# Two picked tiles in each of the first eleven chunks, with all their work done ahead of the main loop, and a new spacing of later double picks

A Trainium2 kernel in raw Bass, reviewed for correctness before it was run.

## The reference

~~~python
import numpy as np
import jax
import jax.numpy as jnp
def _softmax(x, axis=-1):
    return jax.nn.softmax(x, axis=axis)
def _gelu(x):
    return jax.nn.gelu(x, approximate=True)
def _silu(x):
    return jax.nn.silu(x)
def _sigmoid(x):
    return jax.nn.sigmoid(x)
def _layernorm(x, axis=-1, eps=1e-05):
    m = jnp.mean(x, axis=axis, keepdims=True)
    v = jnp.var(x, axis=axis, keepdims=True)
    return (x - m) / jnp.sqrt(v + eps)
def _scatter_add(tgt, idx, src, axis=0):
    return tgt.at[idx].add(src)
def _segment_sum(src, seg, n):
    return jax.ops.segment_sum(src, seg, n)
kernel_name = 'mk_gnn_preln_d1_gnn_r8_2806d4'
def setup_inputs(seed: int=0):
    np.random.seed(seed)
    _w = jnp.asarray
    def _rec_inputs():
        import jax
        import jax.numpy as jnp
        _gk = jax.random.key(seed)
        x = -0.000202 + 1 * jax.random.normal(jax.random.fold_in(_gk, 1), (12500, 64), jnp.float32)
        src = jax.random.randint(jax.random.fold_in(_gk, 2), (400000,), 0, 12500, jnp.int32)
        dst = jax.random.randint(jax.random.fold_in(_gk, 3), (400000,), 0, 12500, jnp.int32)
        _o = jnp.argsort(dst, stable=True)
        src = src[_o]
        dst = dst[_o]
        return (x, src, dst)
    x, src, dst = _rec_inputs()
    def _L0_gnn_setup():
        import jax, jax.numpy as jnp
        import numpy as np
        N_NODES = 12500
        N_EDGES = 200000
        IN_CH = 64
        OUT_CH = 64
        key = jax.random.key(seed)
        k1, k2, k3, k4 = jax.random.split(key, 4)
        x = jax.random.normal(k1, (N_NODES, IN_CH), dtype=jnp.float32)
        edge_index = jax.random.randint(k2, (2, N_EDGES), 0, N_NODES, dtype=jnp.int64)
        W1 = jax.random.normal(k3, (2 * IN_CH, OUT_CH), dtype=jnp.float32) * (1.0 / np.sqrt(2 * IN_CH))
        b1 = jnp.zeros((OUT_CH,), dtype=jnp.float32)
        W2 = jax.random.normal(k4, (OUT_CH, OUT_CH), dtype=jnp.float32) * (1.0 / np.sqrt(OUT_CH))
        b2 = jnp.zeros((OUT_CH,), dtype=jnp.float32)
        return {'x': x, 'edge_index': edge_index, 'W1': W1, 'b1': b1, 'W2': W2, 'b2': b2}
    _L0_gnn_all = _L0_gnn_setup()
    _L0_gnn_in = {k: v for k, v in _L0_gnn_all.items() if k in ('W1', 'b1', 'W2', 'b2')}
    del _L0_gnn_all
    return {'x': x, 'src': src, 'dst': dst, 'L0_gnn_W1': _L0_gnn_in['W1'], 'L0_gnn_b1': _L0_gnn_in['b1'], 'L0_gnn_W2': _L0_gnn_in['W2'], 'L0_gnn_b2': _L0_gnn_in['b2']}
def reference(x, src, dst, L0_gnn_W1, L0_gnn_b1, L0_gnn_W2, L0_gnn_b2):
    import jax
    import jax.numpy as jnp
    def _L0_gnn_ref(x, edge_index, W1, b1, W2, b2):
        import jax, jax.numpy as jnp
        import numpy as np
        N_NODES = 12500
        N_EDGES = 200000
        IN_CH = 64
        OUT_CH = 64
        src = edge_index[0]
        dst = edge_index[1]
        x_i = x[dst]
        x_j = x[src]
        feat = jnp.concatenate([x_i, x_j - x_i], axis=-1)
        h = jnp.maximum(feat @ W1 + b1, 0.0) @ W2 + b2
        out = jax.ops.segment_max(h, dst, num_segments=x.shape[0])
        return jnp.where(jnp.isneginf(out), 0.0, out)
    edge_index = jnp.stack([src, dst])
    h = jnp.maximum(_layernorm(x, axis=-1), 0.0)
    x = x + _L0_gnn_ref(h, edge_index, L0_gnn_W1, L0_gnn_b1, L0_gnn_W2, L0_gnn_b2)
    return x
_drawn_inputs = setup_inputs
def setup_inputs(seed=0):
    import zlib
    import numpy as np
    out = dict(_drawn_inputs(seed))
    spreads = {'L0_gnn_b1': (0.0, 0.1), 'L0_gnn_b2': (0.0, 0.1)}
    factors = {}
    for name, (base, spread) in spreads.items():
        noise = np.random.default_rng([zlib.crc32(name.encode()), seed]).standard_normal(out[name].shape)
        drawn = base * np.exp(spread * noise) if base else spread * noise
        out[name] = jnp.asarray(drawn.astype(out[name].dtype))
    for name, factor in factors.items():
        out[name] = (out[name] * factor).astype(out[name].dtype)
    return out
~~~

## The kernel before

This version passed the check below.

Parts that the change does not touch are left out, as marked.

~~~python
from contextlib import ExitStack
import concourse.bass as bass
from concourse import mybir
F32 = mybir.dt.float32
BF16 = mybir.dt.bfloat16
FP16 = mybir.dt.float16
I32 = mybir.dt.int32
U8 = mybir.dt.uint8
ALU = mybir.AluOpType
ACT = mybir.ActivationFunctionType
AX_X = mybir.AxisListType.X
FLT_MAX = 3.4028234663852886e38
EPS = 1e-5
P = 128
def edge_conv(nc, x, src, dst, W1, b1, W2, b2, out):
    N, C = x.shape
    E = src.shape[0]
    TILES = E // P
    CHUNK = 10
    RING = 21
    CHUNKS = TILES // CHUNK
    TAIL = TILES - CHUNKS * CHUNK
    assert E == P * TILES and 0 < TAIL <= 8 and TAIL % 2 == 1
    W = CHUNK * C
    GROUP = 8
    GROUPS = (CHUNK + GROUP - 1) // GROUP
    NP = 125
    NJ = N // NP
    SPARE = 96
    SPRAY = 112
    assert NP * NJ == N
    PIECES, PJ = 5, NJ // 5
    BLOCK = 160
    SAMPLES = E // BLOCK
    SCOLS = SAMPLES // NP
    SHALF = SCOLS // 2
    TO_WHOLE = 1.5 * (1 << 23)
    assert SCOLS * NP == SAMPLES
    BLK_RING = 28
    BATCH = 10
    SEARCHES = NJ + 1
    AE_RING = 3
    ZW = 2500
    ZEROS = TILES * C // ZW
    assert ZEROS * ZW == TILES * C
    ZQ = 4
    assert ZEROS % ZQ == 0
    assert E + P * NJ < 1 << 24
    OCTET = 8
    PAGES = -(-N // (OCTET * P))
    PARTS = 3
    QUARTER = 32
    assert N - (PAGES - 1) * OCTET * P <= OCTET * QUARTER and PARTS * QUARTER <= P
    KEYS_AHEAD, MATCH_AHEAD, PICK_AHEAD, CHOOSE_AHEAD = 5, 4, 3, 2
    FREE = 2
    PRESET_AT = 5
    PREFIX = 17
    FIRST_PICK = PICK_AHEAD
    PICKS_MOST = 2
    TWICE_FROM, TWICE_EVERY = 40, 13
    def picks_in(c):
        if not FIRST_PICK <= c < CHUNKS:
            return 0
        return 2 if c >= TWICE_FROM and (c - TWICE_FROM) % TWICE_EVERY == 0 else 1
    def picks_below(c):
        return sum(picks_in(d) for d in range(c))
    def picks_of(c):
        return [(picks_below(c) + i, i) for i in range(picks_in(c))]
    def picked_tile(i):
        return CHUNK - 1 - i
    def helped_tile(c):
        return CHUNK - 1 - picks_in(c)
    KEY_RING = 3
    HELP_EVERY, HELP_SEMS = 3, 6
    HELP_FROM, HELP_AHEAD = 24, 9
    EARLY = 2
    SP_ROWS, ACT_ROWS = 24, (20, 20, 16)
    ROW_RING = 8
    SHIFT_AHEAD = HELP_AHEAD + 5
    ROW_BYTES = C * 4
    assert HELP_FROM > RING and SP_ROWS * HELP_EVERY + sum(ACT_ROWS) == P
    assert SP_ROWS % 4 == 0 and len(ACT_ROWS) == HELP_EVERY and ROW_BYTES == 1 << 8
    def helped_late(c):
        return HELP_FROM <= c < CHUNKS and (c - HELP_FROM) % HELP_EVERY == 0
    def helped(c):
        return RING - EARLY <= c < RING or helped_late(c)
    def help_number(c):
        return c - (RING - EARLY) if c < RING else EARLY + (c - HELP_FROM) // HELP_EVERY
    def helped_chunk(n):
        return RING - EARLY + n if n < EARLY else HELP_FROM + (n - EARLY) * HELP_EVERY
    def gathered_tiles(c):
        if c == CHUNKS:
            return TAIL
        return CHUNK - picks_in(c) - helped(c)
    def gathered_count(c):
        return 16 * sum(gathered_tiles(d) for d in range(c % RING, c + 1, RING))
    BATCHED = 13
    BATCHES = -(-(CHUNKS + 1) // BATCHED)
    SRC_RING = 3
    SPLIT_AHEAD, FLAGS_AHEAD = KEYS_AHEAD + 2, 4
    MARKS = 2 * BATCHED
    assert CHUNKS % BATCHED == 0
    PAGES_FIRST = PAGES // 2 + 1
    with ExitStack() as ctx:
        def sb(name, shape, dt=F32):
            return ctx.enter_context(nc.sbuf_tensor(name, shape, dt))
        def psum(name, shape, dt=F32):
            return ctx.enter_context(nc.psum_tensor(name, shape, dt))
        def sem(name):
            return ctx.enter_context(nc.semaphore(name))
        a_table = nc.dram_tensor("a_table", [N, C], F32).ap()
        b_table = nc.dram_tensor("b_table", [N, C], F32).ap()
        edge_rows = nc.dram_tensor("a_edges", [E + P * NJ, C], F32).ap()
        state_rows = nc.dram_tensor("states", [E + 1, C], F32).ap()
        a_edges, states = edge_rows[0:E, :], state_rows[0:E, :]
        rows = sb("rows", [P, RING, W])
        a_fill = sb("a_fill", [P, AE_RING, W])
        state = sb("state", [P, 2, W])
        zt = sb("zt", [P, GROUPS, 512])
        src_idx = sb("src_idx", [P, SRC_RING, BATCHED, CHUNK], I32)
        same = sb("same", [P, TILES])
        keep = sb("keep", [P, 2, 2, BATCHED * CHUNK])
        dst_all = sb("dst_all", [P, TILES + 1], I32)
        shared = sb("shared", [P, PAGES * PARTS * OCTET * C // 2])
        xs = shared[:, 0:NJ * C].rearrange("p (j c) -> p j c", c=C)
        table = shared[:, :].bitcast(BF16).rearrange("p (g t w) -> p g t w", t=PARTS, w=OCTET * C)
        zero_rows = rows[:, PREFIX:RING, :].rearrange("p s w -> p (s w)")[:, 0:ZW]
        page = a_fill[:, :, :].rearrange("p s w -> p (s w)")[:, 0:2 * OCTET * C].rearrange(
            "p (s w) -> p s w", s=2)
        a_rows = sb("a_rows", [P, NJ, C])
# ... lines 131 to 177 left out
        first_dst = sb("first_dst", [P, 1], I32)
        page_i = sb("page_i", [P, PAGES], I32)
        ident_h = sb("ident_h", [P, P], FP16)
        ones_h = sb("ones_h", [P, P], FP16)
# ... lines 182 to 185 left out
        KEY_WORDS = KEY_RING * PAGES * P // 2
# ... lines 187 to 288 left out
        ROW_PARTS = ((0, SPRAY), (SPRAY, NP))
# ... lines 290 to 301 left out
        def _(sp):
# ... lines 303 to 318 left out
            def load_row_idx(d):
                t = d * CHUNK + helped_tile(d)
                n = help_number(d)
                sp.dma_start(row_at[0:1, n % ROW_RING, :], src_lanes[:, t:t + 1].rearrange("p o -> o p"),
                             allow_slow_non_contiguous=True).then_inc(row_idx_loaded[n % 2], 16)
            for n in range(EARLY + 2):
                load_row_idx(helped_chunk(n))
# ... lines 326 to 345 left out
            sp.wait_ge(a_scattered, 16 * NJ)
            sp.wait_ge(page_part, PAGES * PARTS)
            for c in range(CHUNKS + 1):
                if c % BATCHED == 1 and SRC_RING <= c // BATCHED + 2 < BATCHES:
                    q = c // BATCHED + 2
                    over = (q - SRC_RING) * BATCHED + BATCHED - 1
                    sp.wait_ge(gathered[over % RING], gathered_count(over))
                    sp.wait_ge(keys_split, q - SRC_RING + 1)
                    load_src(q)
                tiles = CHUNK if c < CHUNKS else TAIL
# ... lines 356 to 361 left out
                if helped_late(d) and d >= HELP_FROM:
# ... lines 363 to 365 left out
                    help_rows(d, part * SP_ROWS, SP_ROWS)
            sp.wait_ge(picked, picks_below(CHUNKS) + FREE)
            sp.wait_ge(head_stored, 16)
            for a, b in ROW_PARTS:
# ... lines 370 to 377 left out
        def _(pool):
            nc.gpsimd.iota(rank_i[:, :], pattern=[[1, P + 1]], base=0, channel_multiplier=0).then_inc(pool_ranks, 1)
            nc.gpsimd.iota(page_i[:, :], pattern=[[P, PAGES]], base=0, channel_multiplier=1).then_inc(pool_ranks, 1)
            nc.gpsimd.iota(nid_i[0:NP, :], pattern=[[1, SEARCHES]], base=0, channel_multiplier=NJ).then_inc(pool_const, 1)
            nc.gpsimd.memset(ones[:, :], 1.0).then_inc(pool_step, 1)
# ... lines 383 to 435 left out
            for c in range(RING, CHUNKS + 1):
# ... lines 437 to 439 left out
                else:
                    gather_chunk(c, ends_gathered)
            pool.wait_ge(state_stored[0], 16 * (CHUNKS // 2 + 1))
            pool.wait_ge(state_stored[1], 16 * (CHUNKS // 2))
            nc.gpsimd.indirect_dma_start(
                out=head[:, :], out_offset=None, in_=state_rows, in_offset=at(lane_i, 1)).then_inc(head_loaded, 16)
# ... lines 446 to 455 left out
        def _(act):
            act.dma_start(dst_all[1:P, 0:1], dst_lanes[0:P - 1, TILES - 1:TILES],
                          allow_slow_non_contiguous=True).then_inc(dst_loaded, 16)
            counted = [0]
            def count_blocks(until):
                for j in range(counted[0], until):
# ... lines 462 to 464 left out
                    nc.scalar.activation(junk_act[0:NP, j % 2 * BLOCK:(j % 2 + 1) * BLOCK], blocks[0:NP, j % BLK_RING, :],
                                         ACT.Sign, scale=-1.0, bias=nid_half[0:NP, j:j + 1],
                                         accum_out=below[0:NP, j:j + 1]).then_inc(blk_used, 1)
                counted[0] = until
# ... lines 469 to 474 left out
            def deviation(q):
                act.wait_ge(var_ready, q + 1)
                nc.scalar.activation(stat[0:NP, q, 3, :], stat[0:NP, q, 2, :], ACT.Sqrt, scale=1.0 / C,
                                     bias=eps[0:NP, :]).then_inc(sd_ready, 1)
            def evacuate(g):
# ... lines 480 to 484 left out
                if g >= 1:
                    act.wait_ge(a_ready, g)
                    for j in range(4 * (g - 1), 4 * g):
                        last = nc.scalar.activation(xs[0:NP, j, :], ps_m[0:NP, (g - 1) % 2, (j % 4 * 2 + 1) * C:(j % 4 * 2 + 2) * C],
                                                    ACT.Copy, scale=stat[0:NP, j // PJ, 4, j % PJ:j % PJ + 1])
                    last.then_inc(b_ready, 1)
                    if 4 * g % PJ == 0:
                        q = 4 * g // PJ - 1
# ... lines 493 to 502 left out
            def load_page(g):
                first_row = g * OCTET * P
                full = min(P, (N - first_row) // OCTET)
                part = b_table[first_row:first_row + full * OCTET, :].rearrange("(l e) c -> l (e c)", e=OCTET)
                rest = (N - first_row) % OCTET if full < P else 0
                for top in range(0, PARTS * QUARTER, QUARTER) if g == PAGES - 1 else (0,):
                    act.dma_start(page[top:top + full, g % 2, :], part).then_inc(page_loaded[g % 2], 16)
                    if rest:
# ... lines 511 to 521 left out
            for g in range(2):
                load_page(g)
            count_blocks(SEARCHES)
            act.wait_ge(blk_used, SEARCHES)
            act.wait_ge(lane_idx_ready, 1)
            nc.scalar.activation(junk_act[:, 0:TILES], dst_all[:, 1:], ACT.Sign, scale=-1.0, bias=lane[:, 0:1],
                                 accum_out=lane[:, 1:2]).then_inc(first_count, 1)
            def flags(q):
                tiles = min(BATCHED * CHUNK, TILES - q * BATCHED * CHUNK)
                now = same[:, q * BATCHED * CHUNK:q * BATCHED * CHUNK + tiles]
                nc.scalar.activation(keep[:, q % 2, 0, 0:tiles], now, ACT.Relu)
                nc.scalar.activation(keep[:, q % 2, 1, 0:tiles], now, ACT.Copy, scale=FLT_MAX).then_inc(keep_ready, 1)
            def spread_keys(c):
                q, j = divmod(c, BATCHED)
                for n, i in picks_of(c):
                    act.wait_ge(keys_split, q + 1)
                    act.wait_ge(keys_turned, n - 1 + FREE)
                    nc.scalar.activation(key_diag[:, n % 2, :], ident_h[:, :], ACT.Copy,
                                         scale=key_octet[:, q % 2, 0, j, i:i + 1]).then_inc(keys_spread, 1)
            def mask(c):
                for n, i in picks_of(c):
                    act.wait_ge(picked, n + 1 + FREE)
                    act.wait_ge(octets_marked, c // BATCHED + 1)
                    act.wait_ge(chosen, n - 1 + FREE)
                    for o in range(OCTET):
                        last = nc.scalar.activation(masked[:, n % 2, o, :], ps_g[:, n % 2, o * C:(o + 1) * C], ACT.Copy,
                                                    scale=octet_is[:, c % MARKS, i, o:o + 1])
                    last.then_inc(octet_masked, 1)
            act_regs = [act.alloc_register(f"act_row{k}") for k in range(max(ACT_ROWS))]
            def help_rows(d, part):
                n = help_number(d)
                top, count = SP_ROWS * HELP_EVERY + sum(ACT_ROWS[:part]), ACT_ROWS[part]
                act.wait_ge(row_shifted, n + 1)
                act.load(act_regs[0:count], row_at[0:1, n % ROW_RING, top:top + count])
                for p in range(top, top + count):
                    fetch_row(act, act_regs[p - top], p, d).then_inc(rows_helped[n % HELP_SEMS], 16)
            def step(c, k, tiles=CHUNK):
                if (c + FLAGS_AHEAD) % BATCHED == 0 and c >= BATCHED - FLAGS_AHEAD:
                    flags((c + FLAGS_AHEAD) // BATCHED)
                if picks_in(c + KEYS_AHEAD):
                    spread_keys(c + KEYS_AHEAD)
                for g, n in groups(tiles):
                    act.wait_ge(z_turned, c * GROUPS + g + 1)
                    full = n // 2 * P
                    last = nc.scalar.activation(zt[:, g, 0:full], ps_t[:, g, 0:full], ACT.Relu)
                    if n % 2:
                        last = nc.scalar.activation(zt[0:C, g, full:full + P], ps_t[0:C, g, full:full + P], ACT.Relu)
                    last.then_inc(relu_done, 1)
                if picks_in(c + CHOOSE_AHEAD):
                    mask(c + CHOOSE_AHEAD)
                part = (c - HELP_FROM) % HELP_EVERY
                if helped_late(c + HELP_AHEAD - part):
                    help_rows(c + HELP_AHEAD - part, part)
                act.wait_ge(max_step, c * CHUNK + tiles + 1)
                act.dma_start(state_lanes[:, c * W:c * W + tiles * C], state[:, k % 2, 0:tiles * C]
                              ).then_inc(state_stored[k % 2], 16)
            for g in range(PAGES):
                page_loads = g // 2 + 1
                if g == PAGES - 1:
                    page_loads += PARTS * (1 + (N % OCTET > 0)) - 1
                act.wait_ge(page_loaded[g % 2], 16 * page_loads)
                for t in range(PARTS):
                    if t >= 1:
                        act.wait_ge(page_left, 1 + g * (PARTS - 1) + t)
                    nc.scalar.activation(table[:, g, t, :], page[:, g % 2, :], ACT.Copy).then_inc(page_part, 1)
                if g + 2 < PAGES:
                    act.wait_ge(page_part, (g + 1) * PARTS)
                    load_page(g + 2)
            act.wait_ge(page_part, PAGES * PARTS)
            for t in range(1, PARTS):
                quarter = slice(t * QUARTER, (t + 1) * QUARTER)
                nc.scalar.activation(table[quarter, PAGES - 1, 0, :], table[quarter, PAGES - 1, t, :],
                                     ACT.Copy).then_inc(table_ready, 1)
            act.wait_ge(same_ready, 1)
            flags(0)
            act.sem_inc(octet_masked, FREE)
            act.sem_inc(keys_spread, FREE)
            for c in range(-KEYS_AHEAD, 0):
                if picks_in(c + KEYS_AHEAD):
                    spread_keys(c + KEYS_AHEAD)
            for c in range(CHUNKS):
                step(c, c)
                if c == PRESET_AT:
                    act.wait_ge(weights_loaded, 64)
                    nc.scalar.activation(no_edge[:, :], b2_rows[0:1, :], ACT.Copy, scale=-1.0).then_inc(no_edge_row, 1)
                    act.wait_ge(no_edge_row, 1)
                    act.dma_start(state_rows[E:E + 1, :], no_edge[:, :]).then_inc(no_edge_set, 16)
            step(CHUNKS, CHUNKS, TAIL)
            act.wait_ge(state_stored[0], 16 * (CHUNKS // 2 + 1))
            act.wait_ge(state_stored[1], 16 * (CHUNKS // 2))
        @block.tensor
        def _(pe):
            for m in range(SCOLS):
                if m % SHALF == 0:
                    pe.wait_ge(samples_marked, m // SHALF + 1)
                nc.tensor.matmul(ps_s[0:NP, 0:SEARCHES], above[0:NP, m, 0:NP], ones_b[0:NP, :], start=m == 0, stop=False)
                last = nc.tensor.matmul(ps_s[0:NP, 0:SEARCHES], inside[0:NP, m, 0:NP], column[0:NP, m, :],
                                        start=False, stop=m == SCOLS - 1)
            last.then_inc(samples_counted, 1)
            pe.wait_ge(pool_const, 3)
            def turn_h(g):
                if 4 * g % PJ == 0:
                    pe.wait_ge(centred, 4 * g // PJ + 1)
                if g >= 2:
                    pe.wait_ge(ht_ready, g - 1)
                for a in range(2):
                    last = nc.tensor.transpose(ps_t[:, g % 2, a * NP:(a + 1) * NP],
                                               xs[0:NP, 4 * g + 2 * a:4 * g + 2 * a + 2, :].rearrange("p j c -> p (j c)"),
                                               ident[0:NP, 0:NP])
                last.then_inc(ht_ps, 1)
            def products(g):
                pe.wait_ge(ht_ready, g + 1)
                if g >= 2:
                    pe.wait_ge(a_ready, g - 1)
                    pe.wait_ge(b_ready, g - 1)
                for a in range(2):
                    last = nc.tensor.matmul(ps_m[0:NP, g % 2, a * 2 * P:(a + 1) * 2 * P], ht[:, g % 2, a * NP:(a + 1) * NP],
                                            w1_diag[:, :, :, :].rearrange("p h w n -> p (h w n)"), start=True, stop=True)
                last.then_inc(ab_ps, 1)
            pe.wait_ge(w1_ready, 4)
            for g in range(NJ // 4 + 1):
                if g < NJ // 4:
                    turn_h(g)
                if g >= 1:
                    products(g - 1)
            pe.wait_ge(blk_ready, 1)
            pe.wait_ge(diag_ready, 1)
            for f in range(2):
                last = nc.tensor.matmul(ps_s[0:C, f * P:(f + 1) * P], ones[:, 0:C], diag[:, f, :], start=True, stop=True)
            last.then_inc(caps_ps, 1)
            pe.wait_ge(w2_loaded, 32)
            pe.wait_ge(a_ready, NJ // 4)
            pe.wait_ge(b_ready, NJ // 4)
            w2_pair = w2_diag[:, :, :].rearrange("p h n -> p (h n)")
            def turn_keys(c):
                for n, i in picks_of(c):
                    pe.wait_ge(keys_spread, n + 1 + FREE)
                    pe.wait_ge(keys_matched, n - 1 + FREE)
                    nc.tensor.matmul(ps_k[n % 2], ones_h[:, :], key_diag[:, n % 2, :], start=True, stop=True).then_inc(keys_turned, 1)
            def pick(n, pages):
                half = n % 2
                if pages[0] == 0:
                    pe.wait_ge(keys_matched, n + 1 + FREE)
                    pe.wait_ge(octet_masked, n - 1 + FREE)
                for g in pages:
                    for t in range(PARTS if g < PAGES - 1 else 1):
                        last = nc.tensor.matmul(ps_g[:, half, :], key_is[:, n % KEY_RING, g, :], table[:, g, t, :],
                                                start=(g, t) == (0, 0), stop=g == PAGES - 1)
                if pages[-1] == PAGES - 1:
                    last.then_inc(picked, 1)
            def step(c, k, tiles=CHUNK):
                for g, n in groups(tiles):
                    pe.wait_ge(z_ready, c * GROUPS + g + 1)
                    for a, m in pairs(n):
                        t = g * GROUP + a
                        last = nc.tensor.transpose(ps_t[0:m * C, g, a * C:a * C + P],
                                                   rows[:, k % RING, t * C:(t + m) * C], ident[:, :])
                    last.then_inc(z_turned, 1)
                for n, i in picks_of(c + PICK_AHEAD)[:1]:
                    pick(n, range(PAGES_FIRST))
                for g, n in groups(tiles):
                    pe.wait_ge(relu_done, c * GROUPS + g + 1)
                    for a, m in pairs(n):
                        last = nc.tensor.matmul(ps_m[:, g, a * C:(a + m) * C], zt[0:m * C, g, a * C:a * C + P],
                                                w2_pair[0:m * C, 0:m * C], start=True, stop=True)
                    last.then_inc(messages, 1)
                if picks_in(c + KEYS_AHEAD):
                    turn_keys(c + KEYS_AHEAD)
                for n, i in picks_of(c + PICK_AHEAD):
                    pick(n, range(PAGES_FIRST if i == 0 else 0, PAGES))
            pe.sem_inc(picked, FREE)
            pe.sem_inc(keys_turned, FREE)
            pe.wait_ge(table_ready, PARTS - 1)
            pe.wait_ge(caps_ready, 1)
            for c in range(-KEYS_AHEAD, 0):
                if picks_in(c + KEYS_AHEAD):
                    turn_keys(c + KEYS_AHEAD)
            for c in range(CHUNKS):
                step(c, c)
            step(CHUNKS, CHUNKS, TAIL)
            pe.wait_ge(max_step, CHUNKS * CHUNK + TAIL + 1)
            nc.tensor.transpose(ps_s[0:C, P:2 * P], state[:, 0, (TAIL - 1) * C:TAIL * C], ident[:, :]).then_inc(last_turned, 1)
            pe.wait_ge(carry_ready, 1)
            nc.tensor.transpose(ps_s[:, 2 * P:2 * P + C], carry_cap[:, :], ident[0:C, 0:C]).then_inc(carry_turned, 1)
        @block.vector
        def _(dve):
            steps = [0]
            def link(instruction):
                steps[0] += 1
# ... lines 711 to 718 left out
            def nodes(values, n):
                return values[0:NP, 0:n].rearrange("p (o n) -> p o n", o=1).to_broadcast((NP, SHALF, n))
            def samples(k, h, n):
                return smp[0:NP, k, h * SHALF:(h + 1) * SHALF].rearrange("p (m o) -> p m o", o=1).to_broadcast((NP, SHALF, n))
            for h in range(2):
                now = slice(h * SHALF, (h + 1) * SHALF)
# ... lines 725 to 729 left out
                link(nc.vector.scalar_tensor_tensor(smp[0:NP, 3, now], smp[0:NP, 2, now], -float(NJ), smp[0:NP, 0, now],
                                                    ALU.mult, ALU.add))
                nc.vector.tensor_tensor(inside[0:NP, now, 0:NP], nodes(rank, NP), samples(2, h, NP), ALU.is_equal)
                nc.vector.tensor_tensor(above[0:NP, now, 0:NP], nodes(rank, NP), samples(2, h, NP), ALU.is_gt)
                nc.vector.tensor_tensor(column[0:NP, now, :], nodes(rank, SEARCHES), samples(3, h, SEARCHES),
# ... lines 735 to 739 left out
            nc.vector.memset(dst_all[0:1, 0:1], -1)
            nc.vector.memset(ones_h[:, :], 1.0)
            link(nc.vector.memset(w1_diag[:, :, :, :], 0.0))
            dve.wait_ge(pool_const, 3)
            nc.vector.tensor_scalar(nid_half[0:NP, :], nid_i[0:NP, :], -0.5, None, ALU.add).then_inc(consts_set, 1)
            dve.wait_ge(samples_counted, 1)
            link(nc.vector.tensor_scalar(blk[0:NP, :], ps_s[0:NP, 0:SEARCHES], -1.0, 0.0, ALU.add, ALU.max))
            nc.vector.tensor_copy(blk_idx[0:NP, :], blk[0:NP, :]).then_inc(blk_ready, 1)
            nc.vector.memset(page[:, :, :], 0.0).then_inc(page_left, 1)
            def piece(q):
                return xs[0:NP, q * PJ:(q + 1) * PJ, :]
            def spread(values):
                return values.rearrange("p (j o) -> p j o", o=1).to_broadcast((NP, PJ, C))
            def centre(q):
                dve.wait_ge(x_loaded[q], 32)
# ... lines 755 to 798 left out
            for g in range(NJ // 4):
                dve.wait_ge(ab_ps, g + 1)
                for j in range(4 * g, 4 * g + 4):
                    last = nc.vector.scalar_tensor_tensor(a_rows[0:NP, j, :], ps_m[0:NP, g % 2, j % 4 * 2 * C:(j % 4 * 2 + 1) * C],
                                                          stat[0:NP, j // PJ, 4, j % PJ:j % PJ + 1], b1_rows[0:NP, :],
                                                          ALU.mult, ALU.add)
                last.then_inc(a_ready, 1)
            lanes()
            dve.wait_ge(blk_used, SEARCHES)
# ... lines 808 to 824 left out
            for t in range(1, PARTS):
                quarter = page_keys[t * QUARTER:(t + 1) * QUARTER, PAGES - 1:PAGES]
                nc.vector.tensor_scalar(quarter, quarter, -float(t * QUARTER), None, ALU.add)
            nc.vector.tensor_copy(octets[:, :], rank[:, 0:OCTET]).then_inc(picks_set, 1)
            for g in range(PAGES):
                for t in range(PARTS - 1):
                    dve.wait_ge(page_part, g * PARTS + t + 1)
# ... lines 832 to 834 left out
            dve.sem_inc(max_step, 1)
            dve.sem_inc(keys_matched, FREE)
            dve.sem_inc(chosen, FREE)
            def tiles_of(c):
                return CHUNK if c < CHUNKS else TAIL
            def flag(c, kind, t):
                q, j = divmod(c, BATCHED)
                return keep[:, q % 2, kind, j * CHUNK + t:j * CHUNK + t + 1]
            def fill_ready(c):
                dve.wait_ge(a_loaded[c % AE_RING], (c // AE_RING + 1) * 16)
                dve.wait_ge(keep_ready, c // BATCHED + 1)
            def fill(c, t):
                slot = c % AE_RING
                if t == 0:
                    before = a_fill[:, (slot - 1) % AE_RING, W - C:W]
                else:
                    before = a_fill[:, slot, (t - 1) * C:t * C]
                if c * CHUNK + t > 0:
# ... lines 853 to 856 left out
            def add(c):
                dve.wait_ge(fill_step, c * CHUNK + tiles_of(c))
                if c < CHUNKS:
                    dve.wait_ge(gathered[c % RING], gathered_count(c))
                    if helped(c):
                        n = help_number(c)
                        dve.wait_ge(rows_helped[n % HELP_SEMS], 16 * P * (n // HELP_SEMS + 1))
                    if picks_in(c):
                        dve.wait_ge(chosen, picks_below(c + 1) + FREE)
                else:
                    dve.wait_ge(ends_gathered, 16 + 16 * TAIL)
                for g, n in groups(tiles_of(c)):
# ... lines 869 to 871 left out
            def maximum(c, t):
# ... lines 873 to 876 left out
                if t == 0:
                    before = state[:, 1 - half, W - C:W]
                else:
                    before = state[:, half, (t - 1) * C:t * C]
                dve.wait_ge(max_step, c * CHUNK + t + 1)
                nc.vector.scalar_tensor_tensor(state[:, half, t * C:(t + 1) * C], before,
                                               flag(c, 1, t), ps_m[:, g, r * C:(r + 1) * C],
                                               ALU.min, ALU.max).then_inc(max_step, 1)
            def split_keys(q):
                half = q % 2
                column = src_idx[:, q % SRC_RING, :, CHUNK - PICKS_MOST:CHUNK]
                dve.wait_ge(src_loaded[q % SRC_RING], (q // SRC_RING + 1) * 16)
                link(nc.vector.tensor_scalar(key_bits[:, 0, :, :], column, 3, None, ALU.logical_shift_right))
                link(nc.vector.tensor_scalar(key_bits[:, 1, :, :], column, OCTET - 1, None, ALU.bitwise_and))
                if q >= 2:
                    dve.wait_ge(keys_spread, picks_below((q - 1) * BATCHED) + FREE)
                nc.vector.tensor_copy(key_octet[:, half, :, :, :], key_bits[:, :, :, ::-1]).then_inc(keys_split, 1)
                dve.wait_ge(keys_split, q + 1)
                if q >= 2:
                    dve.wait_ge(octet_masked, picks_below((q - 1) * BATCHED) + FREE)
                marked = (P, BATCHED * PICKS_MOST, OCTET)
                nc.vector.tensor_tensor(
                    octet_is[:, half * BATCHED:(half + 1) * BATCHED, :, :].rearrange("p k i o -> p (k i) o"),
                    octets[:, :].rearrange("p (k o) -> p k o", k=1).to_broadcast(marked),
                    key_octet[:, half, 1, :, :].rearrange("p k (i o) -> p (k i) o", o=1).to_broadcast(marked),
                    ALU.is_equal).then_inc(octets_marked, 1)
            def match_keys(c):
                for n, i in picks_of(c):
                    dve.wait_ge(keys_turned, n + 1 + FREE)
                    dve.wait_ge(picked, max(n - KEY_RING + 1, 0) + FREE)
                    nc.vector.tensor_tensor(
                        key_is[:, n % KEY_RING, :, :],
                        ps_k[n % 2].rearrange("p (o e) -> p o e", o=1).to_broadcast((P, PAGES, P)),
                        page_keys[:, :].rearrange("p (g o) -> p g o", o=1).to_broadcast((P, PAGES, P)),
                        ALU.is_equal).then_inc(keys_matched, 1)
            def choose(c, n, i):
                dve.wait_ge(octet_masked, n + 1 + FREE)
                t = picked_tile(i)
                nc.vector.tensor_reduce(rows[:, c % RING, t * C:(t + 1) * C], masked[:, n % 2, :, :].rearrange("p o c -> p c o"),
                                        AX_X, ALU.add).then_inc(chosen, 1)
            split_keys(0)
            for c in range(MATCH_AHEAD):
                if picks_in(c):
                    match_keys(c)
            LEAD = 2
            def fill_all(c):
                fill_ready(c)
                for t in range(CHUNK):
                    fill(c, t)
            for s in range(ZQ):
                dve.wait_ge(zeros_stored[s], 16 * ZEROS // ZQ)
            nc.vector.memset(state[:, 1, W - C:W], -FLT_MAX).then_inc(carry_set, 1)
            dve.wait_ge(ends_gathered, 16)
            dve.wait_ge(carry_set, 1)
            fill_all(0)
            add(0)
            fill_all(1)
            for c in range(CHUNKS):
                add(c + 1)
                if (c + SPLIT_AHEAD) % BATCHED == 0 and c + SPLIT_AHEAD < CHUNKS:
                    split_keys((c + SPLIT_AHEAD) // BATCHED)
                if picks_in(c + MATCH_AHEAD):
                    match_keys(c + MATCH_AHEAD)
                if helped_late(c + SHIFT_AHEAD) and help_number(c + SHIFT_AHEAD) >= EARLY + 2:
                    shift_rows(help_number(c + SHIFT_AHEAD))
                filled = tiles_of(c + 2) if c + 2 <= CHUNKS else 0
                if filled:
                    fill_ready(c + 2)
                if c >= 2:
                    dve.wait_ge(state_stored[c % 2], c // 2 * 16)
                for t in range(CHUNK + LEAD):
                    for n, i in picks_of(c + CHOOSE_AHEAD):
                        if t == CHUNK - 2 + i * LEAD:
                            choose(c + CHOOSE_AHEAD, n, i)
                    if t < filled:
                        fill(c + 2, t)
                    if t >= LEAD:
                        maximum(c, t - LEAD)
            dve.wait_ge(state_stored[0], CHUNKS // 2 * 16)
            for t in range(TAIL):
                maximum(CHUNKS, t)
            dve.wait_ge(last_turned, 1)
            nc.vector.memset(carry[:, 0:1], -FLT_MAX)
            link(nc.vector.tensor_tensor_scan(carry[:, 1:P], caps[:, 1, 0:P - 1], ps_s[0:C, P:2 * P - 1], -FLT_MAX,
                                              ALU.min, ALU.max))
            nc.vector.tensor_tensor(carry_cap[:, :], carry[:, :], caps[:, 0, :], ALU.min).then_inc(carry_ready, 1)
            dve.wait_ge(carry_turned, 1)
            dve.wait_ge(head_loaded, 16)
            nc.vector.tensor_tensor(head_new[:, :], head[:, :], ps_s[:, 2 * P:2 * P + C], ALU.max).then_inc(head_ready, 1)
            dve.wait_ge(x_again, 32)
            for g in range(NJ // BATCH):
                dve.wait_ge(maxima[g], 16 * BATCH)
                part = a_rows[0:NP, g * BATCH:(g + 1) * BATCH, :]
                link(nc.vector.tensor_tensor(part, part, b2_rows[0:NP, :].rearrange("p (o c) -> p o c", o=1)
                                             .to_broadcast((NP, BATCH, C)), ALU.add))
                nc.vector.tensor_tensor(part, part, xs[0:NP, g * BATCH:(g + 1) * BATCH, :], ALU.add).then_inc(out_ready, 1)
_INS = ["x", "src", "dst", "L0_gnn_W1", "L0_gnn_b1", "L0_gnn_W2", "L0_gnn_b2"]
def kernel(**inputs):
# ... lines 975 to 980 left out
    for name in _INS:
        a = _np.ascontiguousarray(inputs[name])
        arrays[f"in_{name}_dram"] = a
        args.append(nc.dram_tensor(f"in_{name}_dram", a.shape, _mybir.dt.from_np(a.dtype), kind="ExternalInput").ap())
    shape = arrays["in_x_dram"].shape
    args.append(nc.dram_tensor("out_dram", shape, _mybir.dt.float32, kind="ExternalOutput").ap())
    edge_conv(nc, *args)
    r = _run(nc, [arrays], core_ids=[0])
    return r.results[0]["out_dram"]
~~~

## The change

Some source rows reach `rows` without a DMA gather: one-hot matmuls against an on-chip table pick them. The change picks two tiles in each of chunks 0 to 10, so the indirect gathers at the start of the loop have less to move. Those 22 picks run through their own pipeline across ScalarE, TensorE and VectorE before chunk 0, and the loop handles picks from chunk 11 on. Later double picks come every 12 chunks instead of every 13.

~~~diff
--- before.py
+++ after.py
@@ -54,19 +54,25 @@
     KEYS_AHEAD, MATCH_AHEAD, PICK_AHEAD, CHOOSE_AHEAD = 5, 4, 3, 2
     FREE = 2
     PRESET_AT = 5
     PREFIX = 17
-    FIRST_PICK = PICK_AHEAD
+    PICKED_FIRST = 11
     PICKS_MOST = 2
-    TWICE_FROM, TWICE_EVERY = 40, 13
+    TWICE_FROM, TWICE_EVERY = 40, 12
     def picks_in(c):
-        if not FIRST_PICK <= c < CHUNKS:
+        if c >= CHUNKS:
             return 0
+        if c < PICKED_FIRST:
+            return PICKS_MOST
         return 2 if c >= TWICE_FROM and (c - TWICE_FROM) % TWICE_EVERY == 0 else 1
     def picks_below(c):
         return sum(picks_in(d) for d in range(c))
     def picks_of(c):
         return [(picks_below(c) + i, i) for i in range(picks_in(c))]
+    FIRST_PICKS = [(c, picks_below(c) + i, i) for c in range(PICKED_FIRST) for i in range(picks_in(c))]
+    MASK_LAG = 2
+    def loop_picks(c):
+        return picks_of(c) if c >= PICKED_FIRST else []
     def picked_tile(i):
         return CHUNK - 1 - i
     def helped_tile(c):
         return CHUNK - 1 - picks_in(c)
@@ -93,15 +99,17 @@
             return TAIL
         return CHUNK - picks_in(c) - helped(c)
     def gathered_count(c):
         return 16 * sum(gathered_tiles(d) for d in range(c % RING, c + 1, RING))
+    assert KEYS_AHEAD <= PICKED_FIRST
     BATCHED = 13
     BATCHES = -(-(CHUNKS + 1) // BATCHED)
     SRC_RING = 3
     SPLIT_AHEAD, FLAGS_AHEAD = KEYS_AHEAD + 2, 4
     MARKS = 2 * BATCHED
     assert CHUNKS % BATCHED == 0
     PAGES_FIRST = PAGES // 2 + 1
+    assert PICKED_FIRST <= BATCHED
     with ExitStack() as ctx:
         def sb(name, shape, dt=F32):
             return ctx.enter_context(nc.sbuf_tensor(name, shape, dt))
         def psum(name, shape, dt=F32):
@@ -530,24 +538,22 @@
                 tiles = min(BATCHED * CHUNK, TILES - q * BATCHED * CHUNK)
                 now = same[:, q * BATCHED * CHUNK:q * BATCHED * CHUNK + tiles]
                 nc.scalar.activation(keep[:, q % 2, 0, 0:tiles], now, ACT.Relu)
                 nc.scalar.activation(keep[:, q % 2, 1, 0:tiles], now, ACT.Copy, scale=FLT_MAX).then_inc(keep_ready, 1)
-            def spread_keys(c):
+            def spread_key(c, n, i):
                 q, j = divmod(c, BATCHED)
-                for n, i in picks_of(c):
-                    act.wait_ge(keys_split, q + 1)
-                    act.wait_ge(keys_turned, n - 1 + FREE)
-                    nc.scalar.activation(key_diag[:, n % 2, :], ident_h[:, :], ACT.Copy,
-                                         scale=key_octet[:, q % 2, 0, j, i:i + 1]).then_inc(keys_spread, 1)
-            def mask(c):
-                for n, i in picks_of(c):
-                    act.wait_ge(picked, n + 1 + FREE)
-                    act.wait_ge(octets_marked, c // BATCHED + 1)
-                    act.wait_ge(chosen, n - 1 + FREE)
-                    for o in range(OCTET):
-                        last = nc.scalar.activation(masked[:, n % 2, o, :], ps_g[:, n % 2, o * C:(o + 1) * C], ACT.Copy,
-                                                    scale=octet_is[:, c % MARKS, i, o:o + 1])
-                    last.then_inc(octet_masked, 1)
+                act.wait_ge(keys_split, q + 1)
+                act.wait_ge(keys_turned, n - 1 + FREE)
+                nc.scalar.activation(key_diag[:, n % 2, :], ident_h[:, :], ACT.Copy,
+                                     scale=key_octet[:, q % 2, 0, j, i:i + 1]).then_inc(keys_spread, 1)
+            def mask(c, n, i):
+                act.wait_ge(picked, n + 1 + FREE)
+                act.wait_ge(octets_marked, c // BATCHED + 1)
+                act.wait_ge(chosen, n - 1 + FREE)
+                for o in range(OCTET):
+                    last = nc.scalar.activation(masked[:, n % 2, o, :], ps_g[:, n % 2, o * C:(o + 1) * C], ACT.Copy,
+                                                scale=octet_is[:, c % MARKS, i, o:o + 1])
+                last.then_inc(octet_masked, 1)
             act_regs = [act.alloc_register(f"act_row{k}") for k in range(max(ACT_ROWS))]
             def help_rows(d, part):
                 n = help_number(d)
                 top, count = SP_ROWS * HELP_EVERY + sum(ACT_ROWS[:part]), ACT_ROWS[part]
@@ -557,19 +563,19 @@
                     fetch_row(act, act_regs[p - top], p, d).then_inc(rows_helped[n % HELP_SEMS], 16)
             def step(c, k, tiles=CHUNK):
                 if (c + FLAGS_AHEAD) % BATCHED == 0 and c >= BATCHED - FLAGS_AHEAD:
                     flags((c + FLAGS_AHEAD) // BATCHED)
-                if picks_in(c + KEYS_AHEAD):
-                    spread_keys(c + KEYS_AHEAD)
+                for n, i in loop_picks(c + KEYS_AHEAD):
+                    spread_key(c + KEYS_AHEAD, n, i)
                 for g, n in groups(tiles):
                     act.wait_ge(z_turned, c * GROUPS + g + 1)
                     full = n // 2 * P
                     last = nc.scalar.activation(zt[:, g, 0:full], ps_t[:, g, 0:full], ACT.Relu)
                     if n % 2:
                         last = nc.scalar.activation(zt[0:C, g, full:full + P], ps_t[0:C, g, full:full + P], ACT.Relu)
                     last.then_inc(relu_done, 1)
-                if picks_in(c + CHOOSE_AHEAD):
-                    mask(c + CHOOSE_AHEAD)
+                for n, i in loop_picks(c + CHOOSE_AHEAD):
+                    mask(c + CHOOSE_AHEAD, n, i)
                 part = (c - HELP_FROM) % HELP_EVERY
                 if helped_late(c + HELP_AHEAD - part):
                     help_rows(c + HELP_AHEAD - part, part)
                 act.wait_ge(max_step, c * CHUNK + tiles + 1)
@@ -595,11 +601,13 @@
             act.wait_ge(same_ready, 1)
             flags(0)
             act.sem_inc(octet_masked, FREE)
             act.sem_inc(keys_spread, FREE)
-            for c in range(-KEYS_AHEAD, 0):
-                if picks_in(c + KEYS_AHEAD):
-                    spread_keys(c + KEYS_AHEAD)
+            for k in range(len(FIRST_PICKS) + MASK_LAG):
+                if k < len(FIRST_PICKS):
+                    spread_key(*FIRST_PICKS[k])
+                if k >= MASK_LAG:
+                    mask(*FIRST_PICKS[k - MASK_LAG])
             for c in range(CHUNKS):
                 step(c, c)
                 if c == PRESET_AT:
                     act.wait_ge(weights_loaded, 64)
@@ -652,13 +660,12 @@
             pe.wait_ge(w2_loaded, 32)
             pe.wait_ge(a_ready, NJ // 4)
             pe.wait_ge(b_ready, NJ // 4)
             w2_pair = w2_diag[:, :, :].rearrange("p h n -> p (h n)")
-            def turn_keys(c):
-                for n, i in picks_of(c):
-                    pe.wait_ge(keys_spread, n + 1 + FREE)
-                    pe.wait_ge(keys_matched, n - 1 + FREE)
-                    nc.tensor.matmul(ps_k[n % 2], ones_h[:, :], key_diag[:, n % 2, :], start=True, stop=True).then_inc(keys_turned, 1)
+            def turn_key(n):
+                pe.wait_ge(keys_spread, n + 1 + FREE)
+                pe.wait_ge(keys_matched, n - 1 + FREE)
+                nc.tensor.matmul(ps_k[n % 2], ones_h[:, :], key_diag[:, n % 2, :], start=True, stop=True).then_inc(keys_turned, 1)
             def pick(n, pages):
                 half = n % 2
                 if pages[0] == 0:
                     pe.wait_ge(keys_matched, n + 1 + FREE)
@@ -676,27 +683,29 @@
                         t = g * GROUP + a
                         last = nc.tensor.transpose(ps_t[0:m * C, g, a * C:a * C + P],
                                                    rows[:, k % RING, t * C:(t + m) * C], ident[:, :])
                     last.then_inc(z_turned, 1)
-                for n, i in picks_of(c + PICK_AHEAD)[:1]:
+                for n, i in loop_picks(c + PICK_AHEAD)[:1]:
                     pick(n, range(PAGES_FIRST))
                 for g, n in groups(tiles):
                     pe.wait_ge(relu_done, c * GROUPS + g + 1)
                     for a, m in pairs(n):
                         last = nc.tensor.matmul(ps_m[:, g, a * C:(a + m) * C], zt[0:m * C, g, a * C:a * C + P],
                                                 w2_pair[0:m * C, 0:m * C], start=True, stop=True)
                     last.then_inc(messages, 1)
-                if picks_in(c + KEYS_AHEAD):
-                    turn_keys(c + KEYS_AHEAD)
-                for n, i in picks_of(c + PICK_AHEAD):
+                for n, i in loop_picks(c + KEYS_AHEAD):
+                    turn_key(n)
+                for n, i in loop_picks(c + PICK_AHEAD):
                     pick(n, range(PAGES_FIRST if i == 0 else 0, PAGES))
             pe.sem_inc(picked, FREE)
             pe.sem_inc(keys_turned, FREE)
             pe.wait_ge(table_ready, PARTS - 1)
             pe.wait_ge(caps_ready, 1)
-            for c in range(-KEYS_AHEAD, 0):
-                if picks_in(c + KEYS_AHEAD):
-                    turn_keys(c + KEYS_AHEAD)
+            for k in range(len(FIRST_PICKS) + 1):
+                if k < len(FIRST_PICKS):
+                    turn_key(FIRST_PICKS[k][1])
+                if k >= 1:
+                    pick(FIRST_PICKS[k - 1][1], range(PAGES))
             for c in range(CHUNKS):
                 step(c, c)
             step(CHUNKS, CHUNKS, TAIL)
             pe.wait_ge(max_step, CHUNKS * CHUNK + TAIL + 1)
@@ -899,26 +908,27 @@
                     octet_is[:, half * BATCHED:(half + 1) * BATCHED, :, :].rearrange("p k i o -> p (k i) o"),
                     octets[:, :].rearrange("p (k o) -> p k o", k=1).to_broadcast(marked),
                     key_octet[:, half, 1, :, :].rearrange("p k (i o) -> p (k i) o", o=1).to_broadcast(marked),
                     ALU.is_equal).then_inc(octets_marked, 1)
-            def match_keys(c):
-                for n, i in picks_of(c):
-                    dve.wait_ge(keys_turned, n + 1 + FREE)
-                    dve.wait_ge(picked, max(n - KEY_RING + 1, 0) + FREE)
-                    nc.vector.tensor_tensor(
-                        key_is[:, n % KEY_RING, :, :],
-                        ps_k[n % 2].rearrange("p (o e) -> p o e", o=1).to_broadcast((P, PAGES, P)),
-                        page_keys[:, :].rearrange("p (g o) -> p g o", o=1).to_broadcast((P, PAGES, P)),
-                        ALU.is_equal).then_inc(keys_matched, 1)
+            def match_key(n):
+                dve.wait_ge(keys_turned, n + 1 + FREE)
+                dve.wait_ge(picked, max(n - KEY_RING + 1, 0) + FREE)
+                nc.vector.tensor_tensor(
+                    key_is[:, n % KEY_RING, :, :],
+                    ps_k[n % 2].rearrange("p (o e) -> p o e", o=1).to_broadcast((P, PAGES, P)),
+                    page_keys[:, :].rearrange("p (g o) -> p g o", o=1).to_broadcast((P, PAGES, P)),
+                    ALU.is_equal).then_inc(keys_matched, 1)
             def choose(c, n, i):
                 dve.wait_ge(octet_masked, n + 1 + FREE)
                 t = picked_tile(i)
                 nc.vector.tensor_reduce(rows[:, c % RING, t * C:(t + 1) * C], masked[:, n % 2, :, :].rearrange("p o c -> p c o"),
                                         AX_X, ALU.add).then_inc(chosen, 1)
             split_keys(0)
-            for c in range(MATCH_AHEAD):
-                if picks_in(c):
-                    match_keys(c)
+            for k in range(len(FIRST_PICKS) + MASK_LAG):
+                if k < len(FIRST_PICKS):
+                    match_key(FIRST_PICKS[k][1])
+                if k >= MASK_LAG:
+                    choose(*FIRST_PICKS[k - MASK_LAG])
             LEAD = 2
             def fill_all(c):
                 fill_ready(c)
                 for t in range(CHUNK):
@@ -934,19 +944,19 @@
             for c in range(CHUNKS):
                 add(c + 1)
                 if (c + SPLIT_AHEAD) % BATCHED == 0 and c + SPLIT_AHEAD < CHUNKS:
                     split_keys((c + SPLIT_AHEAD) // BATCHED)
-                if picks_in(c + MATCH_AHEAD):
-                    match_keys(c + MATCH_AHEAD)
+                for n, i in loop_picks(c + MATCH_AHEAD):
+                    match_key(n)
                 if helped_late(c + SHIFT_AHEAD) and help_number(c + SHIFT_AHEAD) >= EARLY + 2:
                     shift_rows(help_number(c + SHIFT_AHEAD))
                 filled = tiles_of(c + 2) if c + 2 <= CHUNKS else 0
                 if filled:
                     fill_ready(c + 2)
                 if c >= 2:
                     dve.wait_ge(state_stored[c % 2], c // 2 * 16)
                 for t in range(CHUNK + LEAD):
-                    for n, i in picks_of(c + CHOOSE_AHEAD):
+                    for n, i in loop_picks(c + CHOOSE_AHEAD):
                         if t == CHUNK - 2 + i * LEAD:
                             choose(c + CHOOSE_AHEAD, n, i)
                     if t < filled:
                         fill(c + 2, t)
~~~

## The check

The check is the build for the chip, then a run in the instruction-level simulator with its race detector on. The run must end, and the outputs must be finite and agree with the reference within bounds. The ways it can end:

A. it passes
B. a data race: two accesses to the same memory (SBUF, PSUM or DRAM) that nothing orders, a PSUM bank conflict among them
C. a semaphore race: a wait that different increments can meet, or an increment or clear that is not ordered with a wait and can change what the wait sees
D. deadlock or hang: instructions wait on each other for ever, whether the build finds the cycle, the simulator stops, or the run times out
E. NaN or inf turns up in an output or on the way
F. wrong values: finite, but they differ from the reference by more than the check allows
G. a read of memory that was never written or still holds another tile's data, or an access out of bounds
H. the build refuses the kernel: no space, an operand or instruction that the hardware rules do not allow, or a check of the builder such as low-precision accumulation
I. the chip stops the program with an error

## The review, before the run

Constants: CHUNKS = 312, TAIL = 5, PAGES = 13, RING = 21, BATCHED = 13. `FIRST_PICKS` holds n = 0..21. Chunk 11 starts at n = 22.

**Deadlock in the new prologue.** Write S, T, X, P, M, C for spread, turn, match, pick, mask and choose.
- ScalarE runs S_k then M_{k-2}. TensorE runs T_k then P_{k-1}. VectorE runs X_k then C_{k-2}.
- The waits, with FREE = 2, say: S_n after T_{n-2}; T_n after S_n and X_{n-2}; X_n after T_n and P_{n-3}; P_n after X_n and M_{n-2}; M_n after P_n and C_{n-2}; C_n after M_n.
- In trip k, P_{k-1} needs X_{k-1} and M_{k-3}, and M_{k-2} needs P_{k-2}. All three come from trip k-1. C_{k-2} needs M_{k-2} of the same trip, which does not wait on it.
- Every edge goes to an earlier trip or forward inside one trip, so there is no cycle. The tails (24, 23 and 24 trips) finish M_21, P_21 and C_21.
- Outside inputs (`table_ready`, `caps_ready`, `same_ready`, `src_loaded[0]`) already gated the old prologue, which also matched one key there.

**Buffers reused in the prologue.**
- `key_diag[n % 2]`: rewritten after `keys_turned >= n - 1 + FREE`, so T_{n-2} has read it.
- `ps_k[n % 2]`: rewritten after X_{n-2}.
- `key_is[n % 3]`: rewritten after P_{n-3}.
- `ps_g[:, n % 2]`: rewritten after M_{n-2}. Its halves are one full bank each, so TensorE writes one while ScalarE reads the other.
- `masked[n % 2]`: rewritten after C_{n-2}.

**Handover to the loop.** Chunk 11 is spread at ScalarE step 6, turned at TensorE step 6, matched at VectorE trip 7, picked at step 8, and masked and chosen at 9. `add(11)` runs in trip 10. Spread 22 waits for `keys_turned >= 23`, which T_20 meets. No chunk is handled twice or skipped, and SP's final `picks_below(CHUNKS) + FREE` (346 + 2) is reached.

**Gather counts.** `gathered_tiles(c)` gives 8 for c < 11. `choose` fills tiles 9 and 8, and `add` waits on `chosen` and on `gathered_count`. Chunks 19 and 20 still pick one, so their helped tile stays 8.

**Early writes to `rows`.**
- They touch slots 0..10, while `zero_rows` starts at slot 17. Concurrent gathers write other columns.
- Old ScalarE, TensorE and VectorE uses of that space are ordered by the `octet_masked` chain, and `blk_used` was waited for earlier.
- Later gathers or row fetches into tile 8 of a slot come after the earlier chunk's add and `z_turned`.

**Batch data.** `split_keys(0)` covers chunks 0..12, both columns, reversed so that i = 0 is tile 9. `PICKED_FIRST <= BATCHED` is asserted. `octet_is` and `key_octet` are released by `picks_below((q - 1) * BATCHED)`. At VectorE trip 13q-7 those masks date from ScalarE step 13q-16, so the wait cannot block.

**Spacing of 12.**
- Chunks 40, 52, 64 and so on are all 1 mod 3, so they never meet a late helped chunk. They drift against the batches.
- Chunk 52 needs `keys_split >= 5`, which comes at trip 45, and is spread at step 47.
- In a double chunk the second turn needs the match of chunk c+4 in VectorE trip c. That match needs only TensorE step c-1.

**Numerics and shapes.** Picks use the same three-part table, one-hot keys and exact reduce as before. `picks_in` now returns 2 for a negative c, but the negative loops are gone and no shown call passes one.

**Least trust.** The hidden definitions of `masked`, `key_is` and `ps_k` deserve it. If `masked` shares bytes with a buffer some DMA still reads (`a_rows` under the scatter), the first mask lost an ordering that ran through `a_loaded` and `z_ready`. The old prologue already wrote `key_is` at this point, and mask 0 follows match 0 through `picked`. Any wait made for `key_is` therefore covers `masked` too. A leftover use of `FIRST_PICK` in hidden lines would stop the build.

Chances: A 86, B 5, C 1, D 3, E 0.5, F 2, G 1, H 1, I 0.5.
Forecast: A.

## The result

The version passed the check. It also gave the right result on a Trainium2 chip.

## Why

The check and a Trainium2 run both passed. No variant with a part left out was run, so the slips below are worked out by counting.

**The prologue makes progress.** Write S, T, X, P, M, C for spread, turn, match, pick, mask, choose.
- In trip k, ScalarE runs S_k then M_{k-2}. TensorE runs T_k then P_{k-1}. VectorE runs X_k then C_{k-2}.
- `pe.wait_ge(keys_matched, n + 1 + FREE)` makes P_{k-1} need X_{k-1}, from the trip before.
- `act.wait_ge(picked, n + 1 + FREE)` makes M_{k-2} need P_{k-2}, also from the trip before.
- Same-trip needs run only S_k to T_k to X_k and M_{k-2} to C_{k-2}, always forward in code order.

A `MASK_LAG` of 0 would close a cycle (not run). On ScalarE, M_0 would stand before S_1 and wait for `picked` at 3. On TensorE, T_1 stands before P_0 and waits for `keys_spread` at 4, which S_1 gives. Neither could move.

**Rings are reused only after their readers.**
- `key_diag[:, n % 2, :]` and `ps_k[n % 2]` are rewritten behind `n - 1 + FREE` on `keys_turned` and `keys_matched`. That covers T_{n-2} and X_{n-2}.
- `key_is[:, n % KEY_RING]` waits for `max(n - KEY_RING + 1, 0) + FREE` on `picked`, which covers P_{n-3}.
- `ps_g` and `masked` wait on `octet_masked` and `chosen` in the same form.

The waits are those of the old loop; only the order in which they are reached is new.

**Each pick happens once.** `FIRST_PICKS` numbers n = 0 to 21. `loop_picks` returns nothing below chunk 11, and chunk 11 starts at n = 22. It is spread and turned in step 6, matched in trip 7, picked in step 8, masked and chosen in 9, and added in trip 10. One loop call left on `picks_of` would repeat a finished stage; all but the first-half `pick` call, which increments nothing, would also put a semaphore ahead of the data (not run). With `PICKED_FIRST` below `KEYS_AHEAD`, a chunk between the two would be spread and turned by neither part; the new assert forbids it.

**Batch 0 is enough for the prologue.** `split_keys(0)` covers chunks 0 to 12. With `PICKED_FIRST` at 14, ScalarE would wait in the prologue for `keys_split` at 2. The holder, `split_keys(1)`, stands in VectorE trip 6, behind prologue chooses that need ScalarE's masks. `assert PICKED_FIRST <= BATCHED` excludes this.

**Counts agree.** `gathered_tiles` gives 8 for chunks 0 to 10, and `choose` fills tiles 9 and 8. `add` waits for `chosen` at `picks_below(c + 1) + FREE`. The total is 22 + 301 + 23 = 346 picks, which SP's wait on `picked` derives from the same function.

**Spacing of 12.** The double chunks from 40 on are 1 modulo 3 and the late helped chunks 0 modulo 3, and chunks 0 to 10 come before every helped chunk, so a chunk is never both. At spacing 13, chunk 66 was both, so on this point the change is a simplification, not a new risk.

**What stays open.** Several writes now precede VectorE's waits on `zeros_stored` and `ends_gathered`: `choose` into slots 0 to 10 of `rows`, the first writes of `masked` and `ps_g`, and `key_is` slots 1 and 2. The shown code puts `zero_rows` at slot 17 and above. How the other buffers share space lies in left-out lines. There the evidence is that the race detector stayed silent and the outputs were right.

## On a chip

The check counts an unordered PSUM bank conflict among its races, and it passed. On silicon, the Trainium skill's "PSUM — Partial Sum Buffer" says, two engines on one PSUM bank and quadrant at once raise an error and can corrupt data. The prologue can run picks into one `ps_g` half while ScalarE masks the other, as the old loop already could. The reported chip run gave the right result, which is evidence against a harmful collision in that run; that the halves are separate banks rests on the code's 512-column width, since their placement is left out.

## The review in hindsight

The forecast was right. The deciding step was the trip-by-trip graph: "Every edge goes to an earlier trip or forward inside one trip". Together with the ring waits and the handover at n = 22, it closes the prologue's deadlock and ring-reuse questions from shown lines.

One argument was weaker than it read. "The old prologue already wrote `key_is` at this point" holds for slot 0 only. The old code matched chunks 0 to 3 before the loop, and only chunk 3 had a pick, so it matched n = 0. Slots 1 and 2 were first written in trips 0 and 1, behind `add(0)` and the waits on `zeros_stored` and `ends_gathered`. The new code writes them before those waits, so the old pass does not vouch for them, nor does the chain drawn from it to `masked`. The race detector's silence fills that gap. The review did name this area as the least trusted.

## What to carry to other kernels

When work moves from a loop into a prologue shared by several engines, write each engine's trip in code order and check that every wait is met by an earlier trip, or by a step of the same trip that does not itself depend on the waiter. Then check that the prologue and the loop split the numbering without gap or overlap, and that every batch the prologue reads is prepared before it. List separately the buffers whose first write moved ahead of a wait, slot by slot, because an older version vouches only for the slots it wrote at that point.
